# A change to a kernel

A Trainium2 kernel in Tile for eight cores. Each change is traced through the code before it is run; then its result is given, and at the end why.

## The inputs

From the reference program:

~~~python
kernel_name = 'mk_metaformer_d1_conv_nchw768_r4_2f63f2'
_drawn_inputs = setup_float32
def setup_float32(seed: int=0):
    np.random.seed(seed)
    _w = jnp.asarray
    def _rec_inputs():
        import jax
        import jax.numpy as jnp
        _gk = jax.random.key(0)
        x = -0.0002221 + 1 * jax.random.normal(jax.random.fold_in(_gk, 1), (8, 192, 16, 16), jnp.float32)
        return x
    x = _rec_inputs()
    def _L0_conv_setup():
        import jax, jax.numpy as jnp
        import numpy as np
        K = 7
        PAD = K // 2
        EPS = 1e-12
        def _offsets():
            offs = []
            offs += [(i, i) for i in range(K)]
            offs += [(i, K // 2) for i in range(K)]
            offs += [(i, K - 1 - i) for i in range(K)]
            offs += [(K // 2, i) for i in range(K)]
            return offs
        key = jax.random.key(0)
        k1, k2, k3 = jax.random.split(key, 3)
        B, C, H, W = (8, 192, 16, 16)
        OUT_C = 192
        feature = jax.random.normal(k1, (B, C, H, W), dtype=jnp.float32)
        conv_w = jax.random.normal(k2, (OUT_C, C + 4 * K), dtype=jnp.float32) * 0.02
        conv_b = jax.random.normal(k3, (OUT_C,), dtype=jnp.float32) * 0.02
        return {'feature': feature, 'conv_w': conv_w, 'conv_b': conv_b}
    _L0_conv_all = _L0_conv_setup()
    _L0_conv_in = {k: v for k, v in _L0_conv_all.items() if k in ('conv_w', 'conv_b')}
    del _L0_conv_all
    def _L0_ffn_setup():
        import jax, jax.numpy as jnp
        import numpy as np
        E = 8
        TOP_K = 2
        CAP_RATIO = 1.2
        key = jax.random.key(0)
        k1, k2, k3, k4 = jax.random.split(key, 4)
        B, L, D, H = (2, 512, 192, 512)
        x = jax.random.normal(k1, (B, L, D), dtype=jnp.float32)
        Wg = jax.random.normal(k2, (D, E), dtype=jnp.float32) * 0.02
        W1 = jax.random.normal(k3, (E, D, 2 * H), dtype=jnp.float32) * 0.02
        W2 = jax.random.normal(k4, (E, H, D), dtype=jnp.float32) * 0.02
        return {'x': x, 'Wg': Wg, 'W1': W1, 'W2': W2}
    _L0_ffn_all = _L0_ffn_setup()
    _L0_ffn_in = {k: v for k, v in _L0_ffn_all.items() if k in ('Wg', 'W1', 'W2')}
    del _L0_ffn_all
    return {'x': x, 'L0_conv_conv_w': _L0_conv_in['conv_w'], 'L0_conv_conv_b': _L0_conv_in['conv_b'], 'L0_ffn_Wg': _L0_ffn_in['Wg'], 'L0_ffn_W1': _L0_ffn_in['W1'], 'L0_ffn_W2': _L0_ffn_in['W2']}
def setup_float32(seed=0):
    import zlib
    import numpy as np
    out = dict(_drawn_inputs(seed))
    spreads = {}
    factors = {'L0_conv_conv_b': 2.894, 'L0_ffn_Wg': 5.361, 'L0_ffn_W1': 4.639, 'L0_ffn_W2': 4.642}
    for name, (base, spread) in spreads.items():
        noise = np.random.default_rng([zlib.crc32(name.encode()), seed]).standard_normal(out[name].shape)
        drawn = base * np.exp(spread * noise) if base else spread * noise
        out[name] = jnp.asarray(drawn.astype(out[name].dtype))
    for name, factor in factors.items():
        out[name] = (out[name] * factor).astype(out[name].dtype)
    return out
def setup_inputs():
    return {k: jnp.asarray(v).astype(jnp.bfloat16) for k, v in setup_float32(0).items()}
~~~

## The kernel

This version passes the check below.

~~~python
import ml_dtypes
import numpy as np
import concourse.bass as bass
from concourse import mybir
from concourse.libnrt import PhysicalAddress, get_dma_mask_from_physical, logical_to_physical_core_id
F32 = mybir.dt.float32
BF16 = mybir.dt.bfloat16
U32 = mybir.dt.uint32
ALU = mybir.AluOpType
ACTF = mybir.ActivationFunctionType
POOL = mybir.EngineType.Pool
SP = mybir.EngineType.SP
ORDERED = {SP, mybir.EngineType.PE, mybir.EngineType.DVE, mybir.EngineType.Activation, POOL}
B, C, HW = 8, 192, 256
E, H = 8, 512
CAP = 307
PAD = 52
S = 96
GROUPS = [list(range(8))]
def input_shard_spec():
    return {"x": (("core_a", "core_b", "hbm"), None, None, None)}
def offsets():
    K = 7
    o = [(i, i) for i in range(K)] + [(i, 3) for i in range(K)]
    o += [(i, K - 1 - i) for i in range(K)] + [(3, i) for i in range(K)]
    return [(r - 3, c - 3) for r, c in o]
def valid_table():
    t = np.zeros((128, 2, 28), np.float32)
    for blk in range(2):
        for p in range(128):
            h, w = divmod(blk * 128 + p, 16)
            for k, (dr, dc) in enumerate(offsets()):
                t[p, blk, k] = 0 <= h + dr < 16 and 0 <= w + dc < 16
    return t.reshape(128, 56)
def kernel(tc, ins, outs):
    nc = tc.nc
    x, out = ins["x"], outs[0]
    cw_d, cb_d = ins["L0_conv_conv_w"], ins["L0_conv_conv_b"]
    wg_d, w1_d, w2_d = ins["L0_ffn_Wg"], ins["L0_ffn_W1"], ins["L0_ffn_W2"]
    rank_d = nc.dram_tensor("rank_d", [E, 256], BF16)
    wt_d = nc.dram_tensor("wt_d", [256, E], BF16)
    vt_d = nc.inline_tensor(valid_table(), name="valid_tab")
    before = 2.0 * (np.arange(8)[:, None] < np.arange(8)[None, :])
    low_d = nc.inline_tensor(np.repeat(before[:, :, None], 128, 2).astype(ml_dtypes.bfloat16), name="low_tab")
    with (
        tc.sbuf_pool(name="c", bufs=1) as cp,
        tc.sbuf_pool(name="wk", bufs=3) as wk,
        tc.psum_pool(name="ps", bufs=1) as ps,
        tc.manual_schedule(engines=ORDERED),
    ):
        def bank(i, shape, dtype, name):
            return ps.tile(shape, dtype, name=name, tag=f"b{i}")
        xc = cp.tile([96, 2, 256], BF16, name="xc")
        nc.sync.dma_start(xc[:], x[0].rearrange("(j p) h w -> p j (h w)", p=96))
        cw = cp.tile([96, 2, 221], BF16, name="cw")
        nc.scalar.dma_start(cw[:, :, 0:220], cw_d.rearrange("(j p) c -> p j c", p=96))
        wg = cp.tile([96, 2, 8], BF16, name="wg")
        nc.sync.dma_start(wg[:], wg_d.rearrange("(j p) e -> p j e", p=96))
        nc.sync.dma_start(cw[:, :, 220:221], cb_d.rearrange("(j p o) -> p j o", p=96, o=1))
        vt = cp.tile([128, 2, 28], F32, name="vt")
        nc.sync.dma_start(vt[:], vt_d[:, :].rearrange("p (b k) -> p b k", b=2))
        wA = cp.tile([128, E, 1024], BF16, name="wA")
        wB = cp.tile([128, E, 512], BF16, name="wB")
        w2 = cp.tile([128, E, 4, 192], BF16, name="w2")
        def load_1(e):
            ee = slice(e, e + 2)
            nc.sync.dma_start(wA[:, ee], w1_d[ee, 0:128, :].rearrange("e p f -> p e f"))
        def load_2(e):
            ee = slice(e, e + 2)
            for hlf in range(2):
                nc.sync.dma_start(wB[64 * hlf:64 * hlf + 64, ee],
                                  w1_d[ee, 128:192, 512 * hlf:512 * hlf + 512].rearrange("e p f -> p e f"))
        def load_3(e):
            ee = slice(e, e + 2)
            nc.sync.dma_start(w2[:, ee], w2_d[ee].rearrange("e (p b) d -> p e b d", b=4))
        for e in range(0, E - 2, 2):
            load_1(e)
            load_2(e)
            load_3(e)
        pid = nc.sync.partition_id()
        lower = cp.tile([128, 1, 128], BF16, name="lower")
        every = cp.tile([128, 16], BF16, name="every")
        spin = cp.tile([128, 3], F32, name="spin")
        nc.vector.memset(spin[:, 1:2], 1e-6)
        eps6 = spin[:, 1:2]
        nc.vector.memset(spin[0:1, 2:3], 1.0)
        nc.scalar.activation(spin[0:1, 2:3], spin[0:1, 2:3], ACTF.Abs_reciprocal_sqrt)
        shift = cp.tile([128, 128], BF16, name="shift")
        nc.vector.memset(shift[:], 1.0)
        nc.gpsimd.affine_select(shift[:], shift[:], [[-1, 128]], ALU.is_equal, 0.0, base=0, channel_multiplier=1)
        ident = shift[:]
        prods = cp.tile([96, 12, 2, PAD + 256], BF16, name="prods")
        nc.vector.memset(prods[:, :, :, 0:PAD], 0.0)
        neg1 = cp.tile([96, 96], BF16, name="neg1")
        nc.vector.memset(neg1[:], -1.0)
        cen = cp.tile([96, 96], BF16, name="cen")
        nc.vector.tensor_scalar(cen[:], ident[:96, :96], 192.0, -1.0, op0=ALU.mult, op1=ALU.add)
        ones = cp.tile([128, 256], BF16, name="ones")
        nc.vector.memset(ones[:], 1.0)
        mh = cp.tile([128, 2], F32, name="mh")
        nc.vector.memset(mh[:], -0.5)
        eps5 = cp.tile([128, 1], F32, name="eps5")
        nc.vector.memset(eps5[:], 1e-5)
        corrT = [cp.tile([29, 128], BF16, name=f"corrT{b}") for b in range(2)]
        for b in range(2):
            nc.vector.memset(corrT[b][:], 1.0)
        nc.gpsimd.memset(prods[:, :, :, PAD + 204:PAD + 256], 0.0)
        iota8 = cp.tile([128, 8], F32, name="iota8")
        nc.gpsimd.iota(iota8[:], [[1, 8]], base=0, channel_multiplier=0, allow_small_or_imprecise_dtypes=True)
        tri = cp.tile([128, 128], BF16, name="tri")
        nc.gpsimd.memset(tri[:], 2.0)
        nc.gpsimd.affine_select(tri[:], tri[:], [[1, 128]], ALU.is_ge, 0.0, base=0, channel_multiplier=-1)
        nc.gpsimd.affine_select(tri[:], tri[:], [[1, 128]], ALU.not_equal, 1.0, base=0, channel_multiplier=-1)
        twos = cp.tile([128, 128], BF16, name="twos")
        nc.gpsimd.memset(twos[:], 2.0)
        slots = cp.tile([128, S], BF16, name="slots")
        nc.gpsimd.iota(slots[:], [[2, S]], base=1, channel_multiplier=0, allow_small_or_imprecise_dtypes=True)
        slot_no = cp.tile([S, 1], F32, name="slot_no")
        nc.gpsimd.iota(slot_no[:], [[1, 1]], base=1, channel_multiplier=2, allow_small_or_imprecise_dtypes=True)
        ohs = cp.tile([128, 2, 128], BF16, name="ohs")
        for t in (lower, every, ohs):
            nc.gpsimd.memset(t[:], 0.0)
        nc.sync.dma_start(lower[0:8], low_d[:, bass.ds(pid, 1), :])
        mine = cp.tile([1, 16], BF16, name="mine")
        exchange = tc.collective(replica_groups=GROUPS, shared_outs=[every[0:8]], sems=1, stream="cnt")
        cc = exchange.__enter__()
        def spin_pe(n, i):
            idle = bank(i, [128, 256], F32, "idle")
            while n > 0:
                nc.tensor.matmul(idle[:, 0:min(n, 256)], ones[:, 0:128], ones[:, 0:min(n, 256)], start=True, stop=True)
                n -= 256
        cps = [bank(i, [96, 256], F32, f"cps{i}") for i in range(2)]
        for j in range(2):
            for i in range(2):
                nc.tensor.matmul(cps[j][:], (cen if i == j else neg1)[:], xc[:, i, :], start=(i == 0), stop=(i == 1))
        sq = cp.tile([96, 2, 256], BF16, name="sq")
        cc_ = cp.tile([96, 2, 256], BF16, name="cc_")
        for j in range(2):
            nc.scalar.activation(sq[:, j, :], cps[j][:], ACTF.Square, scale=1.0 / 192)
            nc.vector.tensor_scalar(cc_[:, j, :], cps[j][:], 1.0 / 192, None, op0=ALU.mult)
        ssq = bank(2, [96, 256], F32, "ssq")
        wps = bank(3, [96, 2, 192], BF16, "wps")
        def turn_w(oj):
            for j in range(2):
                nc.tensor.transpose(wps[:, j, 96 * oj:96 * oj + 96], cw[:, oj, 96 * j:96 * j + 96], ident[:96, :96])
        csp = bank(5, [96, 8], F32, "csp")
        wgc = cp.tile([96, 2, 9], F32, name="wgc")
        G = cp.tile([96, 2, 2, 18], BF16, name="G")
        nc.vector.memset(wgc[:, :, 8:9], -1.0 / 192)
        for j in range(2):
            nc.tensor.matmul(ssq[:], ones[:96, 0:96], sq[:, j, :], start=(j == 0), stop=(j == 1))
            turn_w(j)
            if j == 0:
                for i in range(2):
                    nc.tensor.matmul(csp[:], ones[:96, 0:96], wg[:, i, :], start=(i == 0), stop=(i == 1))
        nc.vector.scalar_tensor_tensor(wgc[:, :, 0:8], csp[:].unsqueeze(1).to_broadcast([96, 2, 8]), -1.0 / 192, wg[:],
                                       ALU.mult, ALU.add)
        qrow = cp.tile([96, 256], BF16, name="qrow")
        rrow = cp.tile([96, 256], BF16, name="rrow")
        nc.scalar.activation(qrow[:], ssq[:], ACTF.Abs_reciprocal_sqrt, scale=2.0 ** 60)
        nc.scalar.copy(G[:, 0, :, 0:9], wgc[:])
        nc.scalar.activation(rrow[:], ssq[:], ACTF.Abs_reciprocal_sqrt, bias=eps6[:96], scale=1.0 / 192)
        chat = cp.tile([96, 2, 256], BF16, name="chat")
        cr = cp.tile([96, 2, 256], BF16, name="cr")
        nc.vector.tensor_scalar(qrow[:], qrow[:], 1e15 / 2 ** 30, 2.0 ** 30, op0=ALU.min, op1=ALU.mult)
        nc.vector.tensor_tensor(G[:, 1, :, 0:9], wgc[:], G[:, 0, :, 0:9], ALU.subtract)
        nc.vector.tensor_tensor(chat[:], cc_[:], qrow[:].unsqueeze(1).to_broadcast([96, 2, 256]), ALU.mult)
        wcps = bank(4, [29, 192], BF16, "wcps")
        for oj in range(2):
            nc.tensor.transpose(wcps[:, 96 * oj:96 * oj + 96], cw[:, oj, 192:221], ident[:96, :96])
        X = [bank(i, [128, 192], F32, f"X{i}")[:] for i in (6, 7)]
        for blk in range(2):
            for j in range(2):
                nc.tensor.matmul(X[blk][:, 96 * j:96 * j + 96], xc[:, j, 128 * blk:128 * blk + 128], ident[:96, :96],
                                 start=(j == 0), stop=False, skip_group_check=True)
        R0 = bank(5, [128, 4], F32, "R0")
        for col, src in ((0, sq), (2, xc)):
            for blk in range(2):
                for j in range(2):
                    nc.tensor.matmul(R0[:, col + blk:col + blk + 1], src[:, j, 128 * blk:128 * blk + 128], ones[:96, 0:1],
                                     start=(j == 0), stop=(j == 1))
        def window(k, n0, j):
            return prods[:, k, j, PAD + n0:PAD + n0 + 128]
        offs = offsets()
        flat = [dr * 16 + dc for dr, dc in offs]
        half = [(o, s) for o, s in enumerate(flat) if s > 0]
        index = {dd: o for o, dd in enumerate(offs)}
        pooled = [2, 5, 8]
        order = [k for k in range(12) if k not in pooled]
        def product(k):
            o, s = half[k]
            eng = nc.gpsimd if k in pooled else nc.vector
            eng.tensor_tensor(prods[:, k, :, PAD:PAD + 256 - s], chat[:, :, 0:256 - s], chat[:, :, s:256], ALU.mult)
        corr = bank(1, [128, 2, 28], F32, "corr")
        def product_sums(k):
            o, s = half[k]
            neg = index[(-offs[o][0], -offs[o][1])]
            for blk in range(2):
                for col, n0 in ((o, 128 * blk), (neg, 128 * blk - s)):
                    for j in range(2):
                        nc.tensor.matmul(corr[:, blk, col:col + 1], window(k, n0, j), ones[:96, 0:1],
                                         start=(j == 0), stop=(j == 1))
        cenb = cp.tile([128, 2], BF16, name="cenb")
        def centre_sums():
            nc.tensor.matmul(corr[:, :, 3:28:7], ident, cenb[:].unsqueeze(2).to_broadcast([128, 2, 4]), start=True,
                             stop=True)
        nm = cp.tile([128, 2], F32, name="nm")
        rt = cp.tile([128, 2], F32, name="rt")
        nrm = cp.tile([128, 2], F32, name="nrm")
        for k in pooled:
            product(k)
        nc.scalar.activation(rt[:], R0[:, 0:2], ACTF.Abs_reciprocal_sqrt, bias=eps6, scale=1.0 / 192)
        Mp = bank(2, [96, 3, 9], F32, "Mp")
        for i, (c0, n) in enumerate(((0, 96), (96, 96), (192, 29))):
            for oj in range(2):
                for part in range(2):
                    nc.tensor.matmul(Mp[0:n, i, :], cw[:, oj, c0:c0 + n], G[:, part, oj, 0:9],
                                     start=(oj + part == 0), stop=(oj + part == 2))
        wcT = cp.tile([29, 192], BF16, name="wcT")
        wcg = cp.tile([29, 2, 9], BF16, name="wcg")
        nc.scalar.copy(wcT[:], wcps[:])
        nc.scalar.copy(G[:, 0, :, 9:18], Mp[:, 0:2, :])
        nc.scalar.copy(wcg[:, 0, :], Mp[0:29, 2, :])
        WT = cp.tile([96, 2, 192], BF16, name="WT")
        nc.scalar.copy(WT[:], wps[:])
        for k in order[:3]:
            product(k)
        nc.scalar.mul(nm[:], R0[:, 2:4], -1.0 / 192)
        for blk in range(2):
            nc.scalar.mul(nrm[:, blk:blk + 1], nm[:, blk:blk + 1], rt[:, blk:blk + 1])
        nc.vector.tensor_tensor(G[:, 1, :, 9:18], Mp[:, 0:2, :], G[:, 0, :, 9:18], ALU.subtract)
        nc.vector.tensor_tensor(wcg[:, 1, :], Mp[0:29, 2, :], wcg[:, 0, :], ALU.subtract)
        for k in order[3:]:
            product(k)
        nc.vector.tensor_scalar(cenb[:], R0[:, 0:2], 1e30, 1.0, op0=ALU.mult, op1=ALU.min)
        product_sums(order[0])
        product_sums(order[1])
        product_sums(pooled[0])
        product_sums(order[2])
        PQ = bank(4, [128, 2, 18], F32, "PQ")
        for blk in range(2):
            for part in range(2):
                for j in range(2):
                    nc.tensor.matmul(PQ[:, blk, :], xc[:, j, 128 * blk:128 * blk + 128], G[:, part, j, :],
                                     start=(blk + part + j == 0), stop=False, skip_group_check=True)
        wsp = bank(3, [128, 9], F32, "wsp")
        for part in range(2):
            for j in range(2):
                nc.tensor.matmul(wsp[:], ones[:96, 0:128], G[:, part, j, 9:18], start=(part + j == 0),
                                 stop=(part + j == 2))
        wsg = cp.tile([128, 9], F32, name="wsg")
        nc.scalar.copy(wsg[:], wsp[:])
        product_sums(order[3])
        product_sums(pooled[1])
        for k in order[4:7]:
            product_sums(k)
        product_sums(pooled[2])
        for k in order[7:]:
            product_sums(k)
        centre_sums()
        nc.vector.tensor_tensor(cr[:], cc_[:], rrow[:].unsqueeze(1).to_broadcast([96, 2, 256]), ALU.mult)
        rw = cp.tile([128, 2, 9], F32, name="rw")
        zr = cp.tile([128, 2, 9], F32, name="zr")
        for blk in range(2):
            nc.scalar.mul(rw[:, blk, :], wsg[:], nrm[:, blk:blk + 1])
        def conv_x_logits():
            for blk in range(2):
                nc.vector.scalar_tensor_tensor(zr[:, blk, :], PQ[:, blk, 9:18], rt[:, blk:blk + 1], rw[:, blk, :],
                                               ALU.mult, ALU.add)
        def conv_x(blk):
            for j in range(2):
                nc.tensor.matmul(X[blk], cr[:, j, 128 * blk:128 * blk + 128], WT[:, j, :], start=False, stop=False,
                                 skip_group_check=True)
        corrm = cp.tile([128, 2, 28], BF16, name="corrm")
        lgs = cp.tile([128, 2, 9], F32, name="lgs")
        mx = cp.tile([128, 2, 8], F32, name="mx")
        mi = cp.tile([128, 2, 8], U32, name="mi")
        oh = cp.tile([128, 4, 8], BF16, name="oh")
        ohv = oh[:].rearrange("p (b k) e -> p b (k e)", b=2)
        r2 = cp.tile([128, 2], F32, name="r2")
        nm2 = lgs[:, :, 8]
        dev = cp.tile([128, 2, 192], BF16, name="dev")
        ssd = cp.tile([128, 2], F32, name="ssd")
        hh = [cp.tile([128, 256], BF16, name=f"hh{b}") for b in range(2)]
        accb = cp.tile([128, 2, 192], BF16, name="accb")
        ohw = cp.tile([128, 4, 8], F32, name="ohw")
        wt = cp.tile([128, 2, 8], BF16, name="wt")
        ranks = cp.tile([128, 2, 8], F32, name="ranks")
        flag = cp.tile([1, 1], U32, name="flag")
        parts = ((0, 104), (104, 192))
        oT = [cp.tile([b - a, 256], BF16, name=f"oT{a}") for a, b in parts]
        land = [cp.tile([b - a, 8, 256], BF16, name=f"land{a}") for a, b in parts]
        pick = [cp.tile([128, 2, S], BF16, name=f"pick{e}") for e in range(E)]
        nc.vector.tensor_tensor(corrm[:], corr[:], vt[:], ALU.mult)
        cT = [bank(b, [28, 128], BF16, "cT") for b in (3, 5)]
        conv_x(0)
        for blk in range(2):
            nc.tensor.transpose(cT[blk][:], corrm[:, blk, :], ident)
        conv_x_logits()
        nc.scalar.copy(corrT[0][0:28, :], cT[0][:])
        nc.vector.tensor_copy(corrT[1][0:28, :], cT[1][:])
        conv_x(1)
        for blk in range(2):
            for part in range(2):
                nc.tensor.matmul(PQ[:, blk, 0:9], corrT[blk][:], wcg[:, part, :], start=False,
                                 stop=(blk + part == 2), skip_group_check=True)
        for blk in (1, 0):
            nc.tensor.matmul(X[blk], corrT[blk][:], wcT[:], start=False, stop=True, skip_group_check=True)
        nc.vector.tensor_tensor(lgs[:], PQ[:, :, 0:9], zr[:], ALU.add)
        nc.vector.max(mx[:, 0, :], lgs[:, 0, 0:8])
        nc.vector.max(mx[:, 1, :], lgs[:, 1, 0:8])
        for blk in (1, 0):
            nc.scalar.activation(dev[:, blk, :], X[blk], ACTF.Square, bias=nm2[:, blk:blk + 1],
                                 accum_out=ssd[:, blk:blk + 1])
        nc.scalar.activation(r2[:], ssd[:], ACTF.Abs_reciprocal_sqrt, bias=eps5[:], scale=1.0 / 192)
        for blk in range(2):
            nc.vector.max_index(mi[:, blk, :], mx[:, blk, :], lgs[:, blk, 0:8])
        nc.vector.tensor_tensor(oh[:], iota8[:].unsqueeze(1).to_broadcast([128, 4, 8]),
                                mi[:, :, 0:2].rearrange("p b (k o) -> p b k o", o=1).to_broadcast([128, 2, 2, 8]),
                                ALU.is_equal)
        nc.vector.tensor_scalar(hh[1][:, 0:192], X[1], nm2[:, 1:2], None, op0=ALU.add)
        nc.gpsimd.tensor_tensor(ohs[:, :, 0:8], oh[:, 0::2, :], oh[:, 1::2, :], ALU.add)
        spin_pe(700, 0)
        rks = bank(1, [128, 2, 8], F32, "rks")
        first = True
        for blk in range(2):
            for kk in range(2):
                for mat, src in ((tri, blk),) + (((twos, 0),) if blk else ()):
                    nc.tensor.matmul(rks[:, blk, :], mat[:], ohv[:, src, 8 * kk:8 * kk + 8], start=first, stop=True,
                                     skip_group_check=True)
                    first = False
        rkt = bank(3, [128, 272], F32, "rkt")
        cntp = rkt[0:1, 256:272]
        rkT = cp.tile([E, 256], BF16, name="rkT")
        rb = cp.tile([S, E, 256], BF16, name="rb")
        for b in range(2):
            nc.tensor.matmul(rkt[:, 256:272], ones[:, 0:128], ohv[:, b, :], start=(b == 0), stop=(b == 1), skip_group_check=True)
        spin_pe(100, 0)
        for blk in range(2):
            for mat, src in ((tri, blk),) + (((twos, 0),) if blk else ()):
                nc.tensor.matmul(rkt[:, 128 * blk:128 * blk + 128], ohs[:, src, :], mat[:], start=False, stop=True,
                                 skip_group_check=True)
        def pick_slots(e, eng, rr=ranks):
            for blk in (1, 0):
                eng.tensor_scalar(pick[e][:, blk, :], slots[:], rr[:, blk, e:e + 1], r2[:, blk:blk + 1],
                                  op0=ALU.is_equal, op1=ALU.mult)
        nc.gpsimd.tensor_copy(hh[1][:, 192:256], hh[1][:, 128:192])
        pick_slots(0, nc.vector, rks)
        nc.vector.tensor_copy(ranks[:], rks[:])
        pick_slots(1, nc.vector, rks)
        pick_slots(2, nc.vector, rks)
        nc.scalar.activation(hh[0][:, 0:192], X[0], ACTF.Identity, bias=nm2[:, 0:1])
        nc.scalar.copy(hh[0][:, 192:256], hh[0][:, 128:192])
        nc.scalar.copy(mine[:], cntp)
        nc.scalar.copy(rkT[:], rkt[0:E, 0:256])
        (recv,) = cc.sems
        inc = cc.remote_dma_broadcast_einops(every[0:8], mine[:], remote_sem=recv, repeat="R p f -> S (R p) f")
        cc.wait_inc(recv, inc, acquire=[every[0:8]])
        exchange.__exit__(None, None, None)
        nc.sync.dma_start(rank_d[:, :], rkT[:])
        load_1(E - 2)
        nc.sync.dma_start(rb[:], rank_d[:, :].unsqueeze(0).to_broadcast([S, E, 256]))
        n8 = cp.tile([1, 8], F32, name="n8")
        nc.vector.tensor_tensor(n8[:], mine[:, 0:8], mine[:, 8:16], ALU.add)
        pick_slots(4, nc.gpsimd)
        def route_weights():
            dd = cp.tile([128, 2], F32, name="dd")
            nc.gpsimd.tensor_tensor(dd[:], mx[:, :, 0], mx[:, :, 1], ALU.subtract)
            nc.gpsimd.tensor_tensor(dd[:], dd[:], r2[:], ALU.mult)
            th = cp.tile([128, 2, 1], F32, name="th")
            nc.scalar.activation(th[:, :, 0], dd[:], ACTF.Tanh, scale=0.5)
            w12 = cp.tile([128, 2, 2, 1], F32, name="w12")
            nc.gpsimd.tensor_scalar(w12[:, :, 0, :], th[:], 0.5, 0.5, op0=ALU.mult, op1=ALU.add)
            nc.gpsimd.tensor_scalar(w12[:, :, 1, :], th[:], -0.5, 0.5, op0=ALU.mult, op1=ALU.add)
            nc.gpsimd.tensor_tensor(ohw[:], oh[:], w12[:].rearrange("p b k o -> p (b k) o").to_broadcast([128, 4, 8]),
                                    ALU.mult)
        wtb = cp.tile([S, 256, E], BF16, name="wtb")
        def count():
            pos = bank(7, [128, 2, 16], F32, "pos")
            for blk in range(2):
                for mat, src in ((tri, blk),) + (((twos, 0),) if blk else ()):
                    nc.tensor.matmul(pos[:, blk, :], mat[:], ohv[:, src, :], start=(blk == src == 0), stop=False,
                                     skip_group_check=True)
            for blk in range(2):
                nc.tensor.matmul(pos[:, blk, :], lower[:, 0, :], every[:], start=False, stop=True,
                                 skip_group_check=True)
            return pos
        def capacity(pos):
            kw = cp.tile([128, 2, 16], F32, name="kw")
            nc.vector.scalar_tensor_tensor(kw[:], pos[:], float(2 * CAP - 1),
                                           ohw[:].rearrange("p (b k) e -> p b (k e)", b=2), ALU.is_le, ALU.mult)
            nc.vector.tensor_tensor(wt[:], kw[:, :, 0:8], kw[:, :, 8:16], ALU.add)
            nc.sync.dma_start(wt_d[:, :].rearrange("(b p) e -> p b e", p=128), wt[:])
            load_2(E - 2)
            nc.sync.dma_start(wtb[:], wt_d[:, :].unsqueeze(0).to_broadcast([S, 256, E]))
            load_3(E - 2)
        acts, ups, sgs, xg, yss = {}, {}, {}, {}, {}
        outp = {}
        def gather(*ee, i=2, copy=nc.vector.tensor_copy, xp=None, then=lambda: None):
            if xp is None:
                xp = bank(i, [128, len(ee), 2, S], F32, "xp")[:]
            for k, e in enumerate(ee):
                for j in range(2):
                    for blk in (1, 0):
                        nc.tensor.matmul(xp[:, k, j, :], hh[blk][:, 128 * j:128 * j + 128], pick[e][:, blk, :],
                                         start=(blk == 1), stop=(blk == 0))
            then()
            t = wk.tile([128, len(ee), 2, S], BF16, name="xg", tag=f"xg{len(ee)}", bufs=4 if len(ee) == 1 else 2)
            copy(t[:], xp)
            for k, e in enumerate(ee):
                xg[e] = t[:, k]
        def up_a(g, u, a, x, h0=0, h1=4):
            for hb in range(h0, h1):
                for o, dst in ((0, g), (512, u)):
                    nc.tensor.matmul(dst[:, hb - h0, :], a[:, o + hb:o + 512:4], x[:, 0, :], start=(hb == h0), stop=False,
                                     skip_group_check=True)
        def up_b(g, u, b, x, h0=0, h1=4):
            for hb in range(h0, h1):
                for hlf, dst in ((1, u), (0, g)):
                    pp = slice(64 * hlf, 64 * hlf + 64)
                    nc.tensor.matmul(dst[:, hb - h0, :], b[pp, hb:512:4], x[pp, 1, :], start=False, stop=(hb == h1 - 1),
                                     tile_position=(64 * hlf, 0), skip_group_check=True)
        def A(e):
            i = e % 3
            ups[e] = bank(i, [128, 4, S], F32, "g"), bank(3 + i, [128, 4, S], F32, "u")
            up_a(*ups[e], wA[:, e], xg[e])
        def Bs(e):
            up_b(*ups[e], wB[:, e], xg[e])
            sgs[e] = wk.tile([128, 4, S], BF16, name="sg", tag="sg", bufs=4)
            nc.scalar.activation(sgs[e][:], ups[e][1][:], ACTF.Silu)
        def mult(e):
            acts[e] = wk.tile([128, 4, S], BF16, name="act", tag="act", bufs=5)
            nc.vector.tensor_tensor(acts[e][:], ups[e][0][:], sgs[e][:], ALU.mult)
        def down(e, i, c0=0, c1=192, copy=nc.scalar.copy):
            cols = slice(c0, c1)
            y = bank(i, [S, c1 - c0], F32, "y")
            for hb in range(4):
                nc.tensor.matmul(y[:], acts[e][:, hb, :], w2[:, e, hb, cols], start=(hb == 0), stop=(hb == 3))
            if c0 == 0:
                yss[e] = wk.tile([S, 192], BF16, name="ys", tag="ys", bufs=8)
            copy(yss[e][:, cols], y[:])
        put = cp.tile([S, E, 256], BF16, name="put")
        def weights(e0, e1):
            return wtb[:, :, e0:e1].rearrange("s n e -> s e n")
        here = cp.tile([S, E, 256], BF16, name="here")
        def find_tokens(e0, e1):
            nc.vector.tensor_scalar(here[:, e0:e1, :], rb[:, e0:e1, :], slot_no[:], None, op0=ALU.is_equal)
        def slots_to_tokens(eng, e0, e1):
            eng.tensor_tensor(put[:, e0:e1, :], here[:, e0:e1, :], weights(e0, e1), ALU.mult)
        xT = [cp.tile([b - a, 256], BF16, name=f"xT{a}") for a, b in parts]
        def turn_x(tp):
            for j, (a, b) in enumerate(parts):
                for blk in range(2):
                    nc.tensor.transpose(tp[0:b - a, 256 * j + 128 * blk:256 * j + 128 * blk + 128], accb[:, blk, a:b],
                                        ident)
        def copy_x(tp):
            for j, (a, b) in enumerate(parts):
                nc.vector.tensor_copy(xT[j][:], tp[0:b - a, 256 * j:256 * j + 256])
        def scatter(j, *ee):
            if j not in outp:
                a, b = parts[j]
                outp[j] = bank((2, 5)[j], [b - a, 256], F32, f"outp{j}")
            for e in ee:
                nc.tensor.matmul(outp[j][:], yss[e][:, slice(*parts[j])], put[:, e, :],
                                 start=(e == 0), stop=(e == E - 1), skip_group_check=True)
        def overflow():
            wo = cp.tile([128, 2, 8], F32, name="wo")
            nc.vector.scalar_tensor_tensor(wo[:], ranks[:], float(2 * S), wt[:], ALU.is_gt, ALU.mult)
            xT = cp.tile([128, 2, 256], BF16, name="xT")
            for blk in range(2):
                hs = wk.tile([128, 256], BF16, name="hs", tag="hs", bufs=1)
                nc.vector.tensor_scalar(hs[:], hh[blk][:], r2[:, blk:blk + 1], None, op0=ALU.mult)
                xTp = bank(6, [128, 2, 128], BF16, "xTp")
                for j in range(2):
                    nc.tensor.transpose(xTp[:, j, :], hs[:, 128 * j:128 * j + 128], ident)
                nc.vector.tensor_copy(xT[:, :, 128 * blk:128 * blk + 128], xTp[:])
            with tc.For_i(0, E, 1) as ev:
                wAx = wk.tile([128, 1024], BF16, name="wAx", tag="wAx", bufs=1)
                nc.vector.tensor_copy(wAx[:], wA[:, bass.ds(ev, 1)].rearrange("p o f -> p (o f)"))
                wBx = wk.tile([128, 512], BF16, name="wBx", tag="wBx", bufs=1)
                nc.vector.tensor_copy(wBx[:], wB[:, bass.ds(ev, 1)].rearrange("p o f -> p (o f)"))
                w2x = wk.tile([128, 4, 192], BF16, name="w2x", tag="w2x", bufs=1)
                nc.vector.tensor_copy(w2x[:], w2[:, bass.ds(ev, 1)].rearrange("p o b d -> p (o b) d"))
                wx = wk.tile([128, 2], F32, name="wx", tag="wx", bufs=1)
                nc.vector.tensor_copy(wx[:], wo[:, :, bass.ds(ev, 1)].rearrange("p b o -> p (b o)"))
                for blk in range(2):
                    cols = slice(128 * blk, 128 * blk + 128)
                    act = wk.tile([128, 4, 128], BF16, name="actx", tag="actx", bufs=1)
                    for h in (0, 2):
                        g = bank(6, [128, 2, 128], F32, "gx")
                        u = bank(7, [128, 2, 128], F32, "ux")
                        up_a(g, u, wAx, xT[:, :, cols], h, h + 2)
                        up_b(g, u, wBx, xT[:, :, cols], h, h + 2)
                        sg = wk.tile([128, 2, 128], BF16, name="sgx", tag="sgx", bufs=1)
                        nc.scalar.activation(sg[:], u[:], ACTF.Silu)
                        nc.vector.tensor_tensor(act[:, h:h + 2, :], g[:], sg[:], ALU.mult)
                    y = bank(6, [128, 192], F32, "yx")
                    for hb in range(4):
                        nc.tensor.matmul(y[:], act[:, hb, :], w2x[:, hb, :], start=(hb == 0), stop=(hb == 3))
                    nc.vector.scalar_tensor_tensor(accb[:, blk, :], y[:], wx[:, blk:blk + 1], accb[:, blk, :], ALU.mult,
                                                   ALU.add)
            tpx = bank(7, [128, 512], BF16, "tpx")
            turn_x(tpx)
            copy_x(tpx)
        ov = [out[:, a:b].rearrange("b c h w -> c b (h w)") for a, b in parts]
        def give():
            with tc.collective(replica_groups=GROUPS, shared_outs=[t[:] for t in land], sems=2, stream="out") as cc:
                for arm in tc.SwitchCoreId([POOL, SP], n=128):
                    rank_ = arm.logical % 8
                    root = logical_to_physical_core_id(arm.logical - rank_, arm.node_id_4)
                    pa = PhysicalAddress.from_phys(root, node_id=arm.node_id_4)
                    mask = get_dma_mask_from_physical(arm.pa.phys, root)
                    if rank_:
                        for j in range(2):
                            cc.remote_dma(land[j][:, rank_, :], oT[j][:], remote_sem=cc.sems[j], pid=pa.pnc,
                                          routing_id=pa.rid, dma_engine_mask=mask)
                    else:
                        cc.wait_entry_barrier(synchronizes=[t[:] for t in land])
                        n = sum(get_dma_mask_from_physical(
                            logical_to_physical_core_id(arm.logical + k, arm.node_id_4), root).bit_count()
                            for k in range(1, 8))
                        for j in range(2):
                            nc.sync.dma_start(ov[j][:, 0, :], oT[j][:])
                        for j in range(2):
                            cc.wait_inc(cc.sems[j], n, acquire=[land[j][:]])
                            nc.sync.dma_start(ov[j][:, 1:8, :], land[j][:, 1:8, :])
        spin_pe(300, 0)
        nc.scalar.copy(accb[:, 0, :], X[0])
        gather(0, copy=nc.scalar.copy)
        nc.scalar.activation(spin[0:1, 2:3], spin[0:1, 2:3], ACTF.Silu)
        route_weights()
        gather(1, i=4)
        nc.vector.tensor_copy(accb[:, 1, :], X[1])
        top = cp.tile([1, 8], F32, name="top")
        nc.vector.max(top[:], n8[:])
        nc.vector.tensor_copy(flag[:], top[:, 0:1])
        pick_slots(3, nc.vector)
        pick_slots(5, nc.vector)
        pick_slots(6, nc.gpsimd)
        pick_slots(7, nc.gpsimd)
        A(0)
        gather(2)
        A(1)
        pos = count()
        Bs(0)
        Bs(1)
        capacity(pos)
        both = bank(6, [128, 2 * S + 256], F32, "both")
        tp = both[:, 2 * S:].bitcast(BF16)
        gather(3, xp=both[:, 0:2 * S].rearrange("p (k j s) -> p k j s", k=1, j=2), copy=nc.scalar.copy, then=lambda: turn_x(tp))
        mult(0)
        more = nc.values_load(flag[0:1, 0:1], min_val=0, max_val=256)
        mult(1)
        copy_x(tp)
        A(2)
        gather(4, 5, i=7, copy=nc.scalar.copy)
        A(3)
        Bs(2)
        Bs(3)
        down(0, 6)
        down(1, 7)
        mult(2)
        A(4)
        gather(6, 7, i=6, copy=nc.scalar.copy)
        mult(3)
        find_tokens(4, 8)
        find_tokens(0, 4)
        A(5)
        Bs(4)
        Bs(5)
        mult(4)
        down(2, 7)
        mult(5)
        A(6)
        for e in range(4, 8):
            slots_to_tokens(nc.gpsimd, e, e + 1)
        slots_to_tokens(nc.vector, 0, 2)
        slots_to_tokens(nc.vector, 2, 4)
        down(3, 6)
        A(7)
        Bs(6)
        Bs(7)
        c = parts[0][1]
        vcopy = nc.vector.tensor_copy
        mult(6)
        mult(7)
        down(4, 7)
        scatter(0, 0, 1)
        down(5, 6)
        scatter(0, 2, 3)
        down(6, 0, 0, c)
        down(7, 1, 0, c)
        scatter(0, 4, 5)
        scatter(1, 0)
        scatter(0, 6, 7)
        down(6, 3, c, 192)
        down(7, 4, c, 192)
        scatter(1, 1, 2, 3, 4, 5, 6, 7)
        with tc.If(more > S):
            overflow()
        for j in range(2):
            nc.vector.tensor_tensor(oT[j][:], outp[j][:], xT[j][:], ALU.add)
        give()
~~~

## The check

Each version is built for the chip and then run in the instruction-level simulator with its race detector on. The run must end, and the outputs must be finite and agree with the reference within bounds. A version can fail by a data race, a semaphore race, a deadlock, NaN or inf, wrong values, a read of memory that it has not written, or a refusal by the build. The simulator fills memory that was never written with NaN and refuses most reads of bytes that still belong to an earlier tile. Tile gives a tile its slot at its first write; tiles of one tag take their slots in the order in which the code first writes them, while other ready work may be reordered; a deadlock over slots is found when the kernel is built. The race detector takes semaphore waits and drains, with what follows from them, as order. Queue order serves between TensorE's matmuls and transposes, except in the row-tile case below; on another engine it does not order a compute instruction's write after an earlier compute instruction's read, whatever the distance. It also counts as data races, when nothing orders them, two engines on one PSUM bank and 32-partition quadrant, reads included; two matmuls from different row tiles of one tiling mode into one bank and quadrant; and two Pool instructions in which different Q7 cores both read or both write the same 16 partitions, the cores being counted from each operand's start partition. A wait on an engine's compute instruction covers its earlier compute instructions. Most reads of SBUF or PSUM bytes last written under another tensor's name are refused, padding included.

## Change 1, to the kernel above

~~~diff
--- before.py
+++ after.py
@@ -15,7 +15,7 @@
 E, H = 8, 512
 CAP = 307
 PAD = 52
-S = 96
+S = 64
 GROUPS = [list(range(8))]
 def input_shard_spec():
     return {"x": (("core_a", "core_b", "hbm"), None, None, None)}
@@ -400,10 +400,10 @@
             if xp is None:
                 xp = bank(i, [128, len(ee), 2, S], F32, "xp")[:]
             for k, e in enumerate(ee):
-                for j in range(2):
-                    for blk in (1, 0):
+                for blk in (1, 0):
+                    for j in range(2):
                         nc.tensor.matmul(xp[:, k, j, :], hh[blk][:, 128 * j:128 * j + 128], pick[e][:, blk, :],
-                                         start=(blk == 1), stop=(blk == 0))
+                                         start=(k == j == 0 and blk == 1), stop=(blk == 0), skip_group_check=True)
             then()
             t = wk.tile([128, len(ee), 2, S], BF16, name="xg", tag=f"xg{len(ee)}", bufs=4 if len(ee) == 1 else 2)
             copy(t[:], xp)
@@ -456,12 +456,12 @@
         def copy_x(tp):
             for j, (a, b) in enumerate(parts):
                 nc.vector.tensor_copy(xT[j][:], tp[0:b - a, 256 * j:256 * j + 256])
-        def scatter(j, *ee):
-            if j not in outp:
-                a, b = parts[j]
-                outp[j] = bank((2, 5)[j], [b - a, 256], F32, f"outp{j}")
+        def scatter(j, h, *ee):
+            a, b = parts[j]
+            if (j, h) not in outp:
+                outp[j, h] = bank((2, 5, 6, 7)[2 * j + h], [b - a, 128], F32, "outp")
             for e in ee:
-                nc.tensor.matmul(outp[j][:], yss[e][:, slice(*parts[j])], put[:, e, :],
+                nc.tensor.matmul(outp[j, h][:], yss[e][:, a:b], put[:, e, 128 * h:128 * h + 128],
                                  start=(e == 0), stop=(e == E - 1), skip_group_check=True)
         def overflow():
             wo = cp.tile([128, 2, 8], F32, name="wo")
@@ -470,7 +470,7 @@
             for blk in range(2):
                 hs = wk.tile([128, 256], BF16, name="hs", tag="hs", bufs=1)
                 nc.vector.tensor_scalar(hs[:], hh[blk][:], r2[:, blk:blk + 1], None, op0=ALU.mult)
-                xTp = bank(6, [128, 2, 128], BF16, "xTp")
+                xTp = bank(0, [128, 2, 128], BF16, "xTp")
                 for j in range(2):
                     nc.tensor.transpose(xTp[:, j, :], hs[:, 128 * j:128 * j + 128], ident)
                 nc.vector.tensor_copy(xT[:, :, 128 * blk:128 * blk + 128], xTp[:])
@@ -487,19 +487,19 @@
                     cols = slice(128 * blk, 128 * blk + 128)
                     act = wk.tile([128, 4, 128], BF16, name="actx", tag="actx", bufs=1)
                     for h in (0, 2):
-                        g = bank(6, [128, 2, 128], F32, "gx")
-                        u = bank(7, [128, 2, 128], F32, "ux")
+                        g = bank(0, [128, 2, 128], F32, "gx")
+                        u = bank(1, [128, 2, 128], F32, "ux")
                         up_a(g, u, wAx, xT[:, :, cols], h, h + 2)
                         up_b(g, u, wBx, xT[:, :, cols], h, h + 2)
                         sg = wk.tile([128, 2, 128], BF16, name="sgx", tag="sgx", bufs=1)
                         nc.scalar.activation(sg[:], u[:], ACTF.Silu)
                         nc.vector.tensor_tensor(act[:, h:h + 2, :], g[:], sg[:], ALU.mult)
-                    y = bank(6, [128, 192], F32, "yx")
+                    y = bank(0, [128, 192], F32, "yx")
                     for hb in range(4):
                         nc.tensor.matmul(y[:], act[:, hb, :], w2x[:, hb, :], start=(hb == 0), stop=(hb == 3))
                     nc.vector.scalar_tensor_tensor(accb[:, blk, :], y[:], wx[:, blk:blk + 1], accb[:, blk, :], ALU.mult,
                                                    ALU.add)
-            tpx = bank(7, [128, 512], BF16, "tpx")
+            tpx = bank(1, [128, 512], BF16, "tpx")
             turn_x(tpx)
             copy_x(tpx)
         ov = [out[:, a:b].rearrange("b c h w -> c b (h w)") for a, b in parts]
@@ -585,19 +585,27 @@
         mult(6)
         mult(7)
         down(4, 7)
-        scatter(0, 0, 1)
+        for h in range(2):
+            scatter(0, h, 0, 1)
         down(5, 6)
-        scatter(0, 2, 3)
+        for h in range(2):
+            scatter(0, h, 2, 3)
         down(6, 0, 0, c)
         down(7, 1, 0, c)
-        scatter(0, 4, 5)
-        scatter(1, 0)
-        scatter(0, 6, 7)
+        for h in range(2):
+            scatter(0, h, 4, 5)
+        for h in range(2):
+            scatter(1, h, 0)
+        for h in range(2):
+            scatter(0, h, 6, 7)
         down(6, 3, c, 192)
         down(7, 4, c, 192)
-        scatter(1, 1, 2, 3, 4, 5, 6, 7)
+        for h in range(2):
+            scatter(1, h, 1, 2, 3, 4, 5, 6, 7)
         with tc.If(more > S):
             overflow()
         for j in range(2):
-            nc.vector.tensor_tensor(oT[j][:], outp[j][:], xT[j][:], ALU.add)
+            for h in range(2):
+                cols = slice(128 * h, 128 * h + 128)
+                nc.vector.tensor_tensor(oT[j][:, cols], outp[j, h][:], xT[j][:, cols], ALU.add)
         give()
~~~

### Trace

1. Hunks in order.
 - `S` goes from 96 to 64. This resizes `slots`, `slot_no`, `pick`, `rb`, `wtb`, `here`, `put`, `xg`, `g`/`u`, `act`, `ys`, `y` and `both`, and moves the threshold `more > S`.
 - `gather` puts `blk` outside `j`, and only one matmul per tile has start.
 - `scatter` splits each output by token half `h`, giving four tiles in banks 2, 5, 6 and 7.
 - `overflow` moves from banks 6/7 to banks 0/1.
 - The tail calls `scatter` for both halves, and the final add runs in four pieces.

2. Size of S. `slots` holds 1, 3, ..., 127 and `slot_no` is 2p+1 on 64 partitions. A selected token of rank r has rank value 2r+1: `tri` gives 1 on the diagonal and 2 for each earlier token. Slot 63 is therefore 127, and the first token without a slot has 129. `overflow` takes `ranks > float(2 * S)`, that is above 128, so 127 and 129 fall on opposite sides. An unselected token has an even rank value, which never equals an odd slot; its `wt` is 0, so it drops out of `wo` too. `rkT` in bf16 is exact up to 256, and rounding above that cannot come down to 127. No token is lost or counted twice.

3. Is the overflow branch now taken? A core routes 256 tokens × 2 choices over 8 experts, a mean of 64. The maximum is above 64 unless all eight counts are exactly equal, so practically every core runs `overflow()`. That path must be right when executed, not merely buildable; steps 8 and 9 take it up.

4. `gather`, one expert. The matmuls run (blk 1, j 0) with start, (blk 1, j 1), (blk 0, j 0), (blk 0, j 1). The first clears the bits of its whole bank. The second goes to columns 64 to 127, whose bits are clear, and overwrites. The two blk 0 matmuls find set bits and add. This is the Trainium skill's PSUM page: start only on the first group in a bank, the others on disjoint columns. With two experts, k=1 uses columns 128 to 255: its blk 1 matmuls find clear bits, its blk 0 matmuls add. No later start comes between them. Would the old per-j start have been needed for correctness? No: the clear covers the full 2 KiB bank, and the output covers all four quadrants.

5. `gather(3)` in `both`: 2·64+256 = 384 fp32 = 1536 bytes, inside a bank. `tp` starts at byte 512 and holds 512 bf16. `then()` issues the transposes after all four gather matmuls, so clearing bits there cannot damage an open sum. ScalarE's copy and VectorE's `copy_x` share the bank; Tile's bank-level dependencies serialize them.

6. `scatter` slots.
 - Bank 2 last held `g` of expert 5, read by `mult(5)`. Bank 5 held `u` of expert 5, read by the Silu in `Bs(5)`. Both precede `scatter(0, h, 0, 1)`.
 - Bank 7 last held `y` of `down(4, 7)` and bank 6 `y` of `down(5, 6)`. Their first new writer is `scatter(1, h, 0)`, issued after both downs.
 - After those first writes no code before the If asks for banks 2, 5, 6 or 7: the remaining downs use 0, 1, 3 and 4. No old owner waits on a later instruction, so no slot cycle forms.

7. `scatter` sums and shapes. `yss[e][:, a:b]` is [64, 104] or [64, 88]; `put[:, e, 128h:128h+128]` is [64, 128]. The output is [104, 128] or [88, 128]. For j=0 the experts come 0,1 / 2,3 / 4,5 / 6,7; for j=1, 0 and then 1 to 7. Start occurs once per tile and each tile has its own bank.
 K is now 64 from partition 0, so the question is whether this meets another row tile. `up_b` with `hlf=1` uses row tile 64 and wrote bank 5 for expert 5. The Silu waited for those matmuls, and the scatter waits for the Silu's read before taking the slot. That chain orders the two row tiles. In bank 2 `up_b` used row tile 0, the same position.

8. `overflow` banks. Banks 0 and 1 last held `y` of `down(6, 0, 0, c)` and `down(7, 1, 0, c)`, which `nc.scalar.copy` drains. The four live outputs sit in 2, 5, 6 and 7, so they survive. Inside, bank 0 takes `xTp` twice, then `gx` and `yx`; bank 1 takes `ux` and finally `tpx`. Had banks 6/7 been kept here, live outputs would have blocked them; the line `bank(0, [128, 2, 128], BF16, "xTp")` and its fellows avoid that.
 Row tiles: `up_b` sends tile 0 to `g` in bank 0 and tile 64 to `u` in bank 1. Bank 1 earlier got tile 0 for expert 7's `g`; `mult(7)` and the drained `y` stand between, each forcing a wait.

9. `overflow` arithmetic. First trip ev=0, blk 0: h=0 computes hidden blocks 0 and 1, h=2 blocks 2 and 3; `up_a` starts at hb==h0, once per tile. `y` sums four blocks, then `accb` gains y·`wx`. Middle trip ev=3 and last ev=7 only change the slice; non-overflow tokens have `wx` 0 and add exactly zero. `bufs=1` tiles are rewritten across trips behind the loop's full barrier. `hs` is `hh` times `r2`, matching the factor inside `pick`. The local `xT` is [128, 2, 256], while `copy_x` closes over the outer list, so `turn_x(tpx); copy_x(tpx)` refreshes the outer `xT` tiles. The extra bf16 rounding of `accb` is one per overflowing expert of a token, at most two.

10. Final adds. Each reads one PSUM half and the same columns of `xT[j]` into `oT[j][:, cols]`; two halves fill 256 columns for both j. One PSUM input per VectorE instruction is legal. `give()` reads `oT` only after both writes under Tile's tracking.

11. Remaining S users. `rb` and `wtb` are written on exactly the 64 partitions read later. Pool's `put` and `pick` operands all start at partition 0, so each Q7 core keeps its own partitions. SBUF use shrinks.

12. Weighing. No fault was found. The riskiest new access is the live output set in banks 6 and 7 during an overflow branch that is now nearly always executed; the move of its tiles to banks 0 and 1 closes it. The remaining doubt is dynamic behaviour of that branch. The forecast is a pass.

Verdict before the run: it passes the check (chance of passing: 83 in 100).

### Result

The version passed the check.

## Why change 1 passed

A near version deadlocked:

~~~text
concourse.bass_interp.DeadlockException: Deadlock detected!
Tile xTp_905 (needed by I-899, BassTileConditionalBlock from kernel.py::605) is waiting for a slot of tag 'b6' of pool 'ps' (bufs=1); all of that tag's slots are held by outp_865.
If the tiles on a line above must be live at the same time, raise bufs= for their tag or give some of them another tag.
Core 0, ins I-1008, InstTensorTensor from kernel.py::610 deadlocked waiting for instruction I-1006, InstTensorCopy from kernel.py::458 to complete in instruction I-1008
[cut]
~~~

From that version to this one:

~~~diff
--- before.py
+++ after.py
@@ -471,5 +471,5 @@
                 hs = wk.tile([128, 256], BF16, name="hs", tag="hs", bufs=1)
                 nc.vector.tensor_scalar(hs[:], hh[blk][:], r2[:, blk:blk + 1], None, op0=ALU.mult)
-                xTp = bank(6, [128, 2, 128], BF16, "xTp")
+                xTp = bank(0, [128, 2, 128], BF16, "xTp")
                 for j in range(2):
                     nc.tensor.transpose(xTp[:, j, :], hs[:, 128 * j:128 * j + 128], ident)
@@ -488,6 +488,6 @@
                     act = wk.tile([128, 4, 128], BF16, name="actx", tag="actx", bufs=1)
                     for h in (0, 2):
-                        g = bank(6, [128, 2, 128], F32, "gx")
-                        u = bank(7, [128, 2, 128], F32, "ux")
+                        g = bank(0, [128, 2, 128], F32, "gx")
+                        u = bank(1, [128, 2, 128], F32, "ux")
                         up_a(g, u, wAx, xT[:, :, cols], h, h + 2)
                         up_b(g, u, wBx, xT[:, :, cols], h, h + 2)
@@ -495,10 +495,10 @@
                         nc.scalar.activation(sg[:], u[:], ACTF.Silu)
                         nc.vector.tensor_tensor(act[:, h:h + 2, :], g[:], sg[:], ALU.mult)
-                    y = bank(6, [128, 192], F32, "yx")
+                    y = bank(0, [128, 192], F32, "yx")
                     for hb in range(4):
                         nc.tensor.matmul(y[:], act[:, hb, :], w2x[:, hb, :], start=(hb == 0), stop=(hb == 3))
                     nc.vector.scalar_tensor_tensor(accb[:, blk, :], y[:], wx[:, blk:blk + 1], accb[:, blk, :], ALU.mult,
                                                    ALU.add)
-            tpx = bank(7, [128, 512], BF16, "tpx")
+            tpx = bank(1, [128, 512], BF16, "tpx")
             turn_x(tpx)
             copy_x(tpx)
~~~

The weakest place is the overflow branch. It runs between the last `scatter` and the final adds, so all four output tiles are still live inside it. The new `bank((2, 5, 6, 7)[2 * j + h], [b - a, 128], F32, "outp")` gives the `j = 1` halves tags `b6` and `b7`. Each tag of the PSUM pool `ps` has one slot (`bufs=1`), and an `outp` tile keeps its slot until `nc.vector.tensor_tensor(oT[j][:, cols], outp[j, h][:], xT[j][:, cols], ALU.add)` has read it, after the branch.

The near version left `xTp`, `gx`, `yx` on bank 6 and `ux`, `tpx` on bank 7. Its message shows the cycle: `xTp_905`, needed by the conditional block, waits for `b6`, held by `outp_865`; I-1008, one of the final adds, waits for I-1006, an InstTensorCopy from the copy line of `copy_x`; its number, above I-899, points to the call `copy_x(tpx)` at the end of `overflow()`, inside the block. The slot would be freed only by adds that need the branch finished.

Here `xTp = bank(0, [128, 2, 128], BF16, "xTp")` and its fellows use `b0` and `b1`. Their last owners, `y` of `down(6, 0, 0, c)` and `down(7, 1, 0, c)`, are drained by ScalarE copies before the branch. The rule, one slot per tag held until the last reader, comes from the code's `bufs=1` and the message.

On a chip. No chip run of this version is shown, and a pass in the simulator leaves that open.

The trace in hindsight. Step 8 decided it: it names the live outputs in 2, 5, 6 and 7, the drained owners of 0 and 1, and the block that banks 6/7 would have caused. Step 6 supports it before the branch. Step 4's has_written argument recounts correctly: one start per bank, later groups on disjoint columns. Step 5's 384 fp32, 1536 bytes, holds.

Step 3's "practically every core runs" is an estimate about the routed counts; no printed output shows how many cores took the branch. The pass settles the slot question for this build, and step 12's doubt about the branch only so far as it was taken.

To carry over. When a change gives single-slot PSUM tags to tiles read after a conditional block, check that no tile first written inside the block uses those tags.
